# Two-layer recommender MLP with one-hot item head and sigmoid scores

A Trainium2 kernel in raw Bass, and a series of changes to it. Each change is traced through the code, then its result is given.

The 512 interactions are handled as four tiles of 128 rows. The GpSimd queue gathers user embeddings, item embeddings and the item's row of the head weights, which stands in for the one-hot product. For each tile the tensor engine transposes the embeddings, runs both layers in one of two `mlp_ps` banks, and accumulates a bias product and the hidden product in three of six `score_ps` banks. The vector engine applies the first ReLU and adds the gathered head row, the scalar engine copies the transposed embeddings, applies the second ReLU and the sigmoid, and the sync queue stores the result. Semaphores counted per tile and per 512-column block order the engines, and within the tensor engine matmuls start and complete in program order, as the Trainium skill states under "TensorE: Matmul & The Clock Gate".

## The reference

~~~python
import numpy as np
import jax
import jax.numpy as jnp
def _softmax(x, axis=-1):
    return jax.nn.softmax(x, axis=axis)
def _gelu(x):
    return jax.nn.gelu(x, approximate=True)
def _silu(x):
    return jax.nn.silu(x)
def _sigmoid(x):
    return jax.nn.sigmoid(x)
def _layernorm(x, axis=-1, eps=1e-05):
    m = jnp.mean(x, axis=axis, keepdims=True)
    v = jnp.var(x, axis=axis, keepdims=True)
    return (x - m) / jnp.sqrt(v + eps)
def _scatter_add(tgt, idx, src, axis=0):
    return tgt.at[idx].add(src)
def _segment_sum(src, seg, n):
    return jax.ops.segment_sum(src, seg, n)
kernel_name = 'mk_rec_standalone_d1_rec_r8_57d027'
def setup_inputs(seed: int=0):
    np.random.seed(seed)
    _w = jnp.asarray
    def _rec_inputs():
        import jax
        import jax.numpy as jnp
        _rk = jax.random.key(seed)
        r_interactions = jnp.stack([jax.random.randint(jax.random.fold_in(jax.random.fold_in(_rk, 1), 0), (512,), 1, 9997, jnp.int32), jax.random.randint(jax.random.fold_in(jax.random.fold_in(_rk, 1), 1), (512,), 7, 1250, jnp.int32)], axis=1)
        return r_interactions
    r_interactions = _rec_inputs()
    def _L0_rec_setup():
        import jax, jax.numpy as jnp
        import numpy as np
        NUM_USERS = 12500
        NUM_ITEMS = 1250
        USER_DIM = 32
        ITEM_DIM = 32
        H1 = 128
        H2 = 128
        BATCH = 512
        key = jax.random.key(seed)
        ks = jax.random.split(key, 10)
        interactions = jax.random.randint(ks[0], (BATCH, 2), 0, NUM_ITEMS, dtype=jnp.int64)
        users_emb_w = jax.random.normal(ks[1], (NUM_USERS, USER_DIM), dtype=jnp.float32)
        items_emb_w = jax.random.normal(ks[2], (NUM_ITEMS, ITEM_DIM), dtype=jnp.float32)
        d_in = USER_DIM + ITEM_DIM
        w1 = jax.random.normal(ks[3], (H1, d_in), dtype=jnp.float32) / np.sqrt(d_in)
        b1 = jnp.zeros((H1,), dtype=jnp.float32)
        w2 = jax.random.normal(ks[4], (H2, H1), dtype=jnp.float32) / np.sqrt(H1)
        b2 = jnp.zeros((H2,), dtype=jnp.float32)
        head_in = NUM_ITEMS + H2
        w_head = jax.random.normal(ks[5], (NUM_ITEMS, head_in), dtype=jnp.float32) / np.sqrt(head_in)
        b_head = jnp.zeros((NUM_ITEMS,), dtype=jnp.float32)
        return {'interactions': interactions, 'users_emb_w': users_emb_w, 'items_emb_w': items_emb_w, 'w1': w1, 'b1': b1, 'w2': w2, 'b2': b2, 'w_head': w_head, 'b_head': b_head}
    _L0_rec_all = _L0_rec_setup()
    _L0_rec_in = {k: v for k, v in _L0_rec_all.items() if k in ('users_emb_w', 'items_emb_w', 'w1', 'b1', 'w2', 'b2', 'w_head', 'b_head')}
    del _L0_rec_all
    return {'r_interactions': r_interactions, 'L0_rec_users_emb_w': _L0_rec_in['users_emb_w'], 'L0_rec_items_emb_w': _L0_rec_in['items_emb_w'], 'L0_rec_w1': _L0_rec_in['w1'], 'L0_rec_b1': _L0_rec_in['b1'], 'L0_rec_w2': _L0_rec_in['w2'], 'L0_rec_b2': _L0_rec_in['b2'], 'L0_rec_w_head': _L0_rec_in['w_head'], 'L0_rec_b_head': _L0_rec_in['b_head']}
def reference(r_interactions, L0_rec_users_emb_w, L0_rec_items_emb_w, L0_rec_w1, L0_rec_b1, L0_rec_w2, L0_rec_b2, L0_rec_w_head, L0_rec_b_head):
    import jax
    import jax.numpy as jnp
    def _L0_rec_ref(interactions, users_emb_w, items_emb_w, w1, b1, w2, b2, w_head, b_head):
        import jax, jax.numpy as jnp
        import numpy as np
        NUM_USERS = 12500
        NUM_ITEMS = 1250
        USER_DIM = 32
        ITEM_DIM = 32
        H1 = 128
        H2 = 128
        BATCH = 512
        users = interactions[:, 0]
        items = interactions[:, 1]
        all_embed = jnp.concatenate([users_emb_w[users], items_emb_w[items]], axis=1)
        h = jax.nn.relu(all_embed @ w1.T + b1)
        h = jax.nn.relu(h @ w2.T + b2)
        cross = jax.nn.one_hot(items, NUM_ITEMS, dtype=h.dtype)
        head_in = jnp.concatenate([cross, h], axis=1)
        return jax.nn.sigmoid(head_in @ w_head.T + b_head)
    y = _L0_rec_ref(r_interactions, L0_rec_users_emb_w, L0_rec_items_emb_w, L0_rec_w1, L0_rec_b1, L0_rec_w2, L0_rec_b2, L0_rec_w_head, L0_rec_b_head)
    return y
_drawn_inputs = setup_inputs
def setup_inputs(seed=0):
    import zlib
    import numpy as np
    out = dict(_drawn_inputs(seed))
    spreads = {'L0_rec_b1': (0.0, 0.8), 'L0_rec_b2': (0.0, 0.762), 'L0_rec_b_head': (0.0, 0.1)}
    factors = {}
    for name, (base, spread) in spreads.items():
        noise = np.random.default_rng([zlib.crc32(name.encode()), seed]).standard_normal(out[name].shape)
        drawn = base * np.exp(spread * noise) if base else spread * noise
        out[name] = jnp.asarray(drawn.astype(out[name].dtype))
    for name, factor in factors.items():
        out[name] = (out[name] * factor).astype(out[name].dtype)
    return out
~~~

## The kernel

This version passes the check below.

~~~python
from contextlib import ExitStack
import concourse.bass as bass
from concourse import mybir
ALU = mybir.AluOpType
ACT = mybir.ActivationFunctionType
F32 = mybir.dt.float32
BF16 = mybir.dt.bfloat16
I32 = mybir.dt.int32
P = 128
BANK = 512
WITH_ROW = 1
WARM_UPS = 12
DMA = 16
BIAS_PARTS = 3
def rec_scores_kernel(nc: bass.Bass, interactions: bass.AP, users_emb: bass.AP, items_emb: bass.AP, item_rows: bass.AP,
                      mlp_weights: bass.AP, head_h: bass.AP, b_head: bass.AP, out: bass.AP):
    B = interactions.shape[0]
    T = B // P
    DU = users_emb.shape[1]
    N = head_h.shape[1]
    DI = items_emb.shape[1]
    D = DU + DI
    H = head_h.shape[0]
    BP = b_head.shape[0]
    BC = b_head.shape[1]
    NB = -(-N // BANK)
    cols = [(c * BANK, min(N, (c + 1) * BANK)) for c in range(NB)]
    assert B % P == 0 and H == P and BP * BC == N
    with ExitStack() as ctx:
        def sb(name, shape, dt=F32):
            return ctx.enter_context(nc.sbuf_tensor(name, shape, dt))
        def psum(name, shape):
            return ctx.enter_context(nc.psum_tensor(name, shape, F32))
        def sem(name):
            return ctx.enter_context(nc.semaphore(name))
        index = sb("index", [P, T, 2], I32)
        rows = sb("rows", [P, T, D + N])
        scores = rows[:, :, D:D + N]
        early_emb = sb("early_emb", [P, T, D])
        probs = sb("probs", [P, T, N])
        mlp_w = sb("mlp_w", [P, 2 * H + 2])
        w1T = mlp_w[0:D, 0:H]
        w2T = mlp_w[:, H:2 * H]
        b1 = mlp_w[:, 2 * H:2 * H + 1]
        b2 = mlp_w[:, 2 * H + 1:2 * H + 2]
        head_w = sb("head_w", [H, N])
        bias_raw = sb("bias_raw", [BP, BC])
        bias_rest = sb("bias_rest", [BP, 2, BC])
        bias_part = sb("bias_part", [BP, BIAS_PARTS, BC], BF16)
        bias_rows = sb("bias_rows", [BIAS_PARTS, N], BF16)
        ones = sb("ones", [BIAS_PARTS, P], BF16)
        ident = sb("ident", [P, P])
        warm = sb("warm", [P, 1])
        embT = sb("embT", [D, 2, P])
        h1 = sb("h1", [H, 2, P])
        h2 = sb("h2", [H, 2, P])
        mlp_ps = psum("mlp_ps", [P, 2, BANK])
        score_ps = psum("score_ps", [P, 2 * NB, BANK])
        emb = [rows[:, t, 0:D] if t == WITH_ROW else early_emb[:, t, :] for t in range(T)]
        index_in = sem("index_in")
        weights_in = sem("weights_in")
        head_in = sem("head_in")
        bias_in = sem("bias_in")
        bias_rows_in = [sem(f"bias_rows_in{k}") for k in range(BIAS_PARTS)]
        users_in = [sem(f"users_in{t}") for t in range(T)]
        items_in = [sem(f"items_in{t}") for t in range(T)]
        rows_in = [sem(f"rows_in{t}") for t in range(T)]
        items_in[WITH_ROW] = rows_in[WITH_ROW]
        ident_step = sem("ident_step")
        ones_set = sem("ones_set")
        bias_step = sem("bias_step")
        turned = sem("turned")
        embT_set = sem("embT_set")
        layer1 = sem("layer1")
        h1_set = sem("h1_set")
        layer2 = sem("layer2")
        h2_set = sem("h2_set")
        scored = sem("scored")
        added = sem("added")
        probs_set = sem("probs_set")
        stored = sem("stored")
        out_rows = out.rearrange("(p t) n -> p t n", t=T)
        block = ctx.enter_context(nc.Block())
        @block.sync
        def _(sp):
            sp.dma_start(index[:, :, :], interactions.rearrange("(p t) k -> p t k", t=T)).then_inc(index_in, DMA)
            sp.dma_start(mlp_w[:, :], mlp_weights).then_inc(weights_in, DMA)
            for k in range(BIAS_PARTS):
                sp.wait_ge(bias_step, 1 + 2 * k)
                sp.dma_start(bias_rows[k:k + 1, :], bias_part[:, k, :]).then_inc(bias_rows_in[k], DMA)
            for t in range(T):
                for c, (a, b) in enumerate(cols):
                    sp.wait_ge(probs_set, NB * t + c + 1)
                    sp.dma_start(out_rows[:, t, a:b], probs[:, t, a:b]).then_inc(stored, DMA)
            sp.wait_ge(stored, DMA * T * NB)
        @block.gpsimd
        def _(pool):
            pool.memset(ident[:, :], 0.0).then_inc(ident_step, 1)
            pool.wait_ge(ident_step, 1)
            pool.affine_select(out=ident[:, :], in_=ident[:, :], compare_op=ALU.not_equal, fill=1.0,
                               base=0, pattern=[[-1, P]], channel_multiplier=1).then_inc(ident_step, 1)
            pool.wait_ge(index_in, DMA)
            def gather(out, table, t, which, landed):
                pool.indirect_dma_start(
                    out=out, out_offset=None, in_=table,
                    in_offset=bass.IndirectOffsetOnAxis(ap=index[:, t, which:which + 1], axis=0)).then_inc(landed, DMA)
            def users(t):
                gather(emb[t][:, 0:DU], users_emb, t, 0, users_in[t])
            def items(t):
                gather(emb[t][:, DU:D], items_emb, t, 1, items_in[t])
            def whole_rows(t):
                gather(rows[:, t, DU:D + N], item_rows, t, 1, rows_in[t])
            users(0)
            items(0)
            whole_rows(1)
            users(1)
            whole_rows(0)
            for t in range(2, T):
                users(t)
                items(t)
                whole_rows(t)
        @block.tensor
        def _(pe):
            def turn(t):
                pe.wait_ge(users_in[t], DMA)
                pe.wait_ge(items_in[t], DMA)
                pe.transpose(mlp_ps[0:D, t % 2, 0:P], emb[t], ident[:, :]).then_inc(turned, 1)
            def first(t):
                pe.wait_ge(embT_set, t + 1)
                pe.matmul(mlp_ps[:, t % 2, 0:P], w1T, embT[:, t % 2, :], start=True, stop=True).then_inc(layer1, 1)
            def second(t):
                pe.wait_ge(h1_set, t + 1)
                pe.matmul(mlp_ps[:, t % 2, 0:P], w2T, h1[:, t % 2, :], start=True, stop=True).then_inc(layer2, 1)
            def bias(t, c):
                a, b = cols[c]
                if t >= 2:
                    pe.wait_ge(added, NB * (t - 2) + c + 1)
                pe.matmul(score_ps[:, NB * (t % 2) + c, 0:b - a], ones[:, :], bias_rows[:, a:b],
                          start=True, stop=False)
            def score(t, c):
                a, b = cols[c]
                if c == 0:
                    pe.wait_ge(h2_set, t + 1)
                pe.matmul(score_ps[:, NB * (t % 2) + c, 0:b - a], h2[:, t % 2, :], head_w[:, a:b],
                          start=False, stop=True).then_inc(scored, 1)
            def keep_warm(n):
                for _ in range(n):
                    pe.matmul(score_ps[:, 2 * NB - 1, 0:P], ident[:, :], ident[:, :], start=True, stop=True)
            pe.wait_ge(ident_step, 2)
            keep_warm(WARM_UPS)
            pe.wait_ge(weights_in, DMA)
            turn(0)
            keep_warm(1)
            pe.wait_ge(ones_set, 1)
            for k in range(BIAS_PARTS):
                pe.wait_ge(bias_rows_in[k], DMA)
            bias(0, 0)
            bias(0, 1)
            first(0)
            keep_warm(2)
            bias(0, 2)
            bias(1, 0)
            second(0)
            keep_warm(2)
            bias(1, 1)
            bias(1, 2)
            turn(1)
            pe.wait_ge(head_in, DMA)
            for t in range(T):
                if t >= 2:
                    bias(t, 0)
                score(t, 0)
                if t + 1 < T:
                    first(t + 1)
                if t >= 2:
                    bias(t, 1)
                score(t, 1)
                if t + 1 < T:
                    second(t + 1)
                if t >= 2:
                    bias(t, 2)
                score(t, 2)
                if t + 2 < T:
                    turn(t + 2)
        @block.vector
        def _(dve):
            dve.memset(ones[:, :], 1.0).then_inc(ones_set, 1)
            dve.wait_ge(bias_in, DMA)
            rest = bias_raw[:, :]
            for k in range(BIAS_PARTS):
                dve.tensor_copy(bias_part[:, k, :], rest).then_inc(bias_step, 1)
                if k < BIAS_PARTS - 1:
                    dve.wait_ge(bias_step, 2 * k + 1)
                    dve.tensor_tensor(bias_rest[:, k, :], rest, bias_part[:, k, :], ALU.subtract).then_inc(bias_step, 1)
                    dve.wait_ge(bias_step, 2 * k + 2)
                    rest = bias_rest[:, k, :]
            def relu1(t):
                dve.wait_ge(layer1, t + 1)
                dve.tensor_scalar(h1[:, t % 2, :], mlp_ps[:, t % 2, 0:P], b1, 0.0, ALU.add, ALU.max).then_inc(h1_set, 1)
            def add(t, c):
                a, b = cols[c]
                dve.wait_ge(scored, NB * t + c + 1)
                dve.tensor_tensor(scores[:, t, a:b], score_ps[:, NB * (t % 2) + c, 0:b - a],
                                  scores[:, t, a:b], ALU.add).then_inc(added, 1)
            dve.wait_ge(weights_in, DMA)
            relu1(0)
            for t in range(T):
                if t + 1 < T:
                    relu1(t + 1)
                dve.wait_ge(rows_in[t], DMA)
                for c in range(NB):
                    add(t, c)
        @block.scalar
        def _(act):
            act.dma_start(bias_raw[:, :], b_head).then_inc(bias_in, DMA)
            act.dma_start(head_w[:, :], head_h).then_inc(head_in, DMA)
            act.wait_ge(ident_step, 2)
            act.activation(warm[:, :], ident[:, 0:1], ACT.Sigmoid)
            def copy_embT(t):
                act.wait_ge(turned, t + 1)
                act.activation(embT[:, t % 2, :], mlp_ps[0:D, t % 2, 0:P], ACT.Copy).then_inc(embT_set, 1)
            def relu2(t):
                act.wait_ge(layer2, t + 1)
                act.activation(h2[:, t % 2, :], mlp_ps[:, t % 2, 0:P], ACT.Relu, bias=b2).then_inc(h2_set, 1)
            def sigmoid(t, c):
                a, b = cols[c]
                act.wait_ge(added, NB * t + c + 1)
                act.activation(probs[:, t, a:b], scores[:, t, a:b], ACT.Sigmoid).then_inc(probs_set, 1)
            act.wait_ge(weights_in, DMA)
            copy_embT(0)
            relu2(0)
            copy_embT(1)
            for t in range(T):
                if t + 1 < T:
                    relu2(t + 1)
                if t + 2 < T:
                    copy_embT(t + 2)
                for c in range(NB):
                    sigmoid(t, c)
def kernel(r_interactions, L0_rec_users_emb_w, L0_rec_items_emb_w, L0_rec_w1, L0_rec_b1, L0_rec_w2, L0_rec_b2,
           L0_rec_w_head, L0_rec_b_head):
    import numpy as np
    import concourse.bacc as bacc
    from concourse.bass_utils import run_bass_kernel_spmd
    n_items = L0_rec_items_emb_w.shape[0]
    hidden, d_in = L0_rec_w1.shape
    headT = np.ascontiguousarray(np.transpose(L0_rec_w_head))
    item_rows = np.concatenate([L0_rec_items_emb_w, headT[0:n_items]], axis=1)
    mlp_weights = np.zeros((hidden, 2 * hidden + 2), dtype=L0_rec_w1.dtype)
    mlp_weights[0:d_in, 0:hidden] = np.transpose(L0_rec_w1)
    mlp_weights[:, hidden:2 * hidden] = np.transpose(L0_rec_w2)
    mlp_weights[:, 2 * hidden] = L0_rec_b1
    mlp_weights[:, 2 * hidden + 1] = L0_rec_b2
    spread = max(p for p in range(1, 129) if n_items % p == 0)
    arrays = {
        "interactions": np.ascontiguousarray(r_interactions),
        "users_emb": np.ascontiguousarray(L0_rec_users_emb_w),
        "items_emb": np.ascontiguousarray(L0_rec_items_emb_w),
        "item_rows": np.ascontiguousarray(item_rows),
        "mlp_weights": mlp_weights,
        "head_h": np.ascontiguousarray(headT[n_items:]),
        "b_head": np.ascontiguousarray(np.reshape(L0_rec_b_head, (spread, n_items // spread))),
    }
    nc = bacc.Bacc("TRN2", target_bir_lowering=False, num_devices=1)
    args = [nc.dram_tensor(name, a.shape, mybir.dt.from_np(a.dtype), kind="ExternalInput").ap()
            for name, a in arrays.items()]
    out = nc.dram_tensor("item_probs", (r_interactions.shape[0], n_items), F32, kind="ExternalOutput").ap()
    rec_scores_kernel(nc, *args, out)
    ran = run_bass_kernel_spmd(nc, [arrays], core_ids=[0])
    return ran.results[0]["item_probs"]
~~~

## The check

Each version is built for the chip and then run in the instruction-level simulator with its race detector on. The run must end, and the outputs must be finite and agree with the reference within bounds. A version can fail by a data race (a PSUM bank conflict among them), a semaphore race, a deadlock, NaN or inf, wrong values, a read of memory that it has not written, or a refusal by the build. The simulator fills memory that was never written with NaN and refuses most reads of bytes that still belong to an earlier tile.

## Change 1, to the kernel above

~~~diff
--- before.py
+++ after.py
@@ -9,7 +9,7 @@
 P = 128
 BANK = 512
 WITH_ROW = 1
-WARM_UPS = 12
+WARM_UPS = 11
 DMA = 16
 BIAS_PARTS = 3
 def rec_scores_kernel(nc: bass.Bass, interactions: bass.AP, users_emb: bass.AP, items_emb: bass.AP, item_rows: bass.AP,
@@ -143,25 +143,20 @@
                     pe.wait_ge(h2_set, t + 1)
                 pe.matmul(score_ps[:, NB * (t % 2) + c, 0:b - a], h2[:, t % 2, :], head_w[:, a:b],
                           start=False, stop=True).then_inc(scored, 1)
-            def keep_warm(n):
-                for _ in range(n):
-                    pe.matmul(score_ps[:, 2 * NB - 1, 0:P], ident[:, :], ident[:, :], start=True, stop=True)
             pe.wait_ge(ident_step, 2)
-            keep_warm(WARM_UPS)
+            for _ in range(WARM_UPS):
+                pe.matmul(mlp_ps[:, 1, 0:P], ident[:, :], ident[:, :], start=True, stop=True)
             pe.wait_ge(weights_in, DMA)
             turn(0)
-            keep_warm(1)
             pe.wait_ge(ones_set, 1)
             for k in range(BIAS_PARTS):
                 pe.wait_ge(bias_rows_in[k], DMA)
             bias(0, 0)
             bias(0, 1)
             first(0)
-            keep_warm(2)
             bias(0, 2)
             bias(1, 0)
             second(0)
-            keep_warm(2)
             bias(1, 1)
             bias(1, 2)
             turn(1)
@@ -230,13 +225,15 @@
             copy_embT(0)
             relu2(0)
             copy_embT(1)
-            for t in range(T):
-                if t + 1 < T:
-                    relu2(t + 1)
+            relu2(1)
+            for t in range(T):
+                sigmoid(t, 0)
+                sigmoid(t, 1)
                 if t + 2 < T:
                     copy_embT(t + 2)
-                for c in range(NB):
-                    sigmoid(t, c)
+                sigmoid(t, 2)
+                if t + 2 < T:
+                    relu2(t + 2)
 def kernel(r_interactions, L0_rec_users_emb_w, L0_rec_items_emb_w, L0_rec_w1, L0_rec_b1, L0_rec_w2, L0_rec_b2,
            L0_rec_w_head, L0_rec_b_head):
     import numpy as np
~~~

The change sends 11 warm-up matmuls into `mlp_ps`, drops the `keep_warm` calls between the first matmuls, and reorders the scalar engine's `relu2`, `copy_embT` and `sigmoid` calls. Two things are to be checked: whether every wait in the new scalar order can be met without work queued behind it, and whether the warm-up results in `mlp_ps[:, 1, 0:P]` are overwritten before anything reads that bank.

`probs_set` is waited on only by the sync queue, so no other compute engine needs a `sigmoid`. `relu2(1)` waits for `layer2` at 2; `second(1)` needs `copy_embT(1)`, which is ahead of it, and `relu1(1)`, which precedes every add. `sigmoid(t, c)` needs `added` at 3t + c + 1, from score (t, c) and `relu1(t + 1)`, whose inputs come from scalar calls already issued. `copy_embT(t + 2)` needs `turn(t + 2)`, placed after `score(t, 2)`, with `relu2(t)` done. `relu2(t + 2)` needs `second(t + 2)`, whose `copy_embT(t + 2)` stands two calls earlier. Every wait points backwards in the scalar queue.

The 11 warm-ups write bank 1 of `mlp_ps`. `copy_embT(1)` is the bank's first reader: it waits for `turned` at 2 and reads partitions 0 to 63, which `turn(1)` has replaced. `first(1)` then writes all 128 partitions with `start=True` before `relu1(1)` reads them at `layer1` 2. By "TensorE: Matmul & The Clock Gate" of the Trainium skill these matmuls complete in program order, so no warm-up lands late.

Verdict: it passes the check.

Result: the version passed the check.

## Change 2, on top of change 1

~~~diff
--- before.py
+++ after.py
@@ -8,11 +8,10 @@
 I32 = mybir.dt.int32
 P = 128
 BANK = 512
-WITH_ROW = 1
-WARM_UPS = 11
+WARM_UPS = 16
 DMA = 16
 BIAS_PARTS = 3
-def rec_scores_kernel(nc: bass.Bass, interactions: bass.AP, users_emb: bass.AP, items_emb: bass.AP, item_rows: bass.AP,
+def rec_scores_kernel(nc: bass.Bass, interactions: bass.AP, users_emb: bass.AP, items_emb: bass.AP, head_items: bass.AP,
                       mlp_weights: bass.AP, head_h: bass.AP, b_head: bass.AP, out: bass.AP):
     B = interactions.shape[0]
     T = B // P
@@ -34,9 +33,8 @@
         def sem(name):
             return ctx.enter_context(nc.semaphore(name))
         index = sb("index", [P, T, 2], I32)
-        rows = sb("rows", [P, T, D + N])
-        scores = rows[:, :, D:D + N]
-        early_emb = sb("early_emb", [P, T, D])
+        emb = sb("emb", [P, T, D])
+        scores = sb("scores", [P, T, N])
         probs = sb("probs", [P, T, N])
         mlp_w = sb("mlp_w", [P, 2 * H + 2])
         w1T = mlp_w[0:D, 0:H]
@@ -56,7 +54,6 @@
         h2 = sb("h2", [H, 2, P])
         mlp_ps = psum("mlp_ps", [P, 2, BANK])
         score_ps = psum("score_ps", [P, 2 * NB, BANK])
-        emb = [rows[:, t, 0:D] if t == WITH_ROW else early_emb[:, t, :] for t in range(T)]
         index_in = sem("index_in")
         weights_in = sem("weights_in")
         head_in = sem("head_in")
@@ -64,8 +61,7 @@
         bias_rows_in = [sem(f"bias_rows_in{k}") for k in range(BIAS_PARTS)]
         users_in = [sem(f"users_in{t}") for t in range(T)]
         items_in = [sem(f"items_in{t}") for t in range(T)]
-        rows_in = [sem(f"rows_in{t}") for t in range(T)]
-        items_in[WITH_ROW] = rows_in[WITH_ROW]
+        heads_in = [sem(f"heads_in{t}") for t in range(T)]
         ident_step = sem("ident_step")
         ones_set = sem("ones_set")
         bias_step = sem("bias_step")
@@ -104,27 +100,23 @@
                 pool.indirect_dma_start(
                     out=out, out_offset=None, in_=table,
                     in_offset=bass.IndirectOffsetOnAxis(ap=index[:, t, which:which + 1], axis=0)).then_inc(landed, DMA)
-            def users(t):
-                gather(emb[t][:, 0:DU], users_emb, t, 0, users_in[t])
-            def items(t):
-                gather(emb[t][:, DU:D], items_emb, t, 1, items_in[t])
-            def whole_rows(t):
-                gather(rows[:, t, DU:D + N], item_rows, t, 1, rows_in[t])
-            users(0)
-            items(0)
-            whole_rows(1)
-            users(1)
-            whole_rows(0)
-            for t in range(2, T):
-                users(t)
-                items(t)
-                whole_rows(t)
+            def embeddings(t):
+                gather(emb[:, t, 0:DU], users_emb, t, 0, users_in[t])
+                gather(emb[:, t, DU:D], items_emb, t, 1, items_in[t])
+            def head_rows(t):
+                gather(scores[:, t, :], head_items, t, 1, heads_in[t])
+            embeddings(0)
+            embeddings(1)
+            for t in range(T):
+                head_rows(t)
+                if t + 2 < T:
+                    embeddings(t + 2)
         @block.tensor
         def _(pe):
             def turn(t):
                 pe.wait_ge(users_in[t], DMA)
                 pe.wait_ge(items_in[t], DMA)
-                pe.transpose(mlp_ps[0:D, t % 2, 0:P], emb[t], ident[:, :]).then_inc(turned, 1)
+                pe.transpose(mlp_ps[0:D, t % 2, 0:P], emb[:, t, :], ident[:, :]).then_inc(turned, 1)
             def first(t):
                 pe.wait_ge(embT_set, t + 1)
                 pe.matmul(mlp_ps[:, t % 2, 0:P], w1T, embT[:, t % 2, :], start=True, stop=True).then_inc(layer1, 1)
@@ -199,12 +191,13 @@
                                   scores[:, t, a:b], ALU.add).then_inc(added, 1)
             dve.wait_ge(weights_in, DMA)
             relu1(0)
-            for t in range(T):
-                if t + 1 < T:
-                    relu1(t + 1)
-                dve.wait_ge(rows_in[t], DMA)
+            relu1(1)
+            for t in range(T):
+                dve.wait_ge(heads_in[t], DMA)
                 for c in range(NB):
                     add(t, c)
+                if t + 2 < T:
+                    relu1(t + 2)
         @block.scalar
         def _(act):
             act.dma_start(bias_raw[:, :], b_head).then_inc(bias_in, DMA)
@@ -225,15 +218,13 @@
             copy_embT(0)
             relu2(0)
             copy_embT(1)
-            relu2(1)
-            for t in range(T):
-                sigmoid(t, 0)
-                sigmoid(t, 1)
+            for t in range(T):
+                if t + 1 < T:
+                    relu2(t + 1)
                 if t + 2 < T:
                     copy_embT(t + 2)
-                sigmoid(t, 2)
-                if t + 2 < T:
-                    relu2(t + 2)
+                for c in range(NB):
+                    sigmoid(t, c)
 def kernel(r_interactions, L0_rec_users_emb_w, L0_rec_items_emb_w, L0_rec_w1, L0_rec_b1, L0_rec_w2, L0_rec_b2,
            L0_rec_w_head, L0_rec_b_head):
     import numpy as np
@@ -242,7 +233,6 @@
     n_items = L0_rec_items_emb_w.shape[0]
     hidden, d_in = L0_rec_w1.shape
     headT = np.ascontiguousarray(np.transpose(L0_rec_w_head))
-    item_rows = np.concatenate([L0_rec_items_emb_w, headT[0:n_items]], axis=1)
     mlp_weights = np.zeros((hidden, 2 * hidden + 2), dtype=L0_rec_w1.dtype)
     mlp_weights[0:d_in, 0:hidden] = np.transpose(L0_rec_w1)
     mlp_weights[:, hidden:2 * hidden] = np.transpose(L0_rec_w2)
@@ -253,7 +243,7 @@
         "interactions": np.ascontiguousarray(r_interactions),
         "users_emb": np.ascontiguousarray(L0_rec_users_emb_w),
         "items_emb": np.ascontiguousarray(L0_rec_items_emb_w),
-        "item_rows": np.ascontiguousarray(item_rows),
+        "head_items": np.ascontiguousarray(headT[0:n_items]),
         "mlp_weights": mlp_weights,
         "head_h": np.ascontiguousarray(headT[n_items:]),
         "b_head": np.ascontiguousarray(np.reshape(L0_rec_b_head, (spread, n_items // spread))),
~~~

The change gathers embeddings and head rows into separate buffers, `emb` and `scores`, writes the vector loop with `relu1(t + 2)` behind the adds of tile `t`, which is the same order as before, restores the earlier scalar order and issues 16 warm-ups. Two things are to be checked: whether the waits among `relu1`, `relu2`, `second` and `add` form no cycle, and whether `users_in`, `items_in` and `heads_in` cover every gathered byte before its first reader.

The vector queue issues `relu1(0)`, `relu1(1)`, then the adds of tile t and `relu1(t + 2)`. In scalar trip t, `relu2(t + 1)` needs `second(t + 1)`, which needs `relu1(t + 1)`. For t = 0 that one precedes all adds. For t = 1 it is `relu1(2)`, behind `add(0, 2)`, which waits for `scored` at 3 and `heads_in[0]`. `relu1(2)` itself needs `first(2)`, hence `relu2(1)` and `copy_embT(2)`, both in scalar trip 0. For t = 2, `relu1(3)` follows `add(1, 2)`, and `first(3)` also needs `added` at 1 through `bias(2, 0)`. No add waits for a `sigmoid`, so the chain always runs back to earlier work.

Each gather has its own semaphore, raised by 16. `users_in[t]` covers `emb` columns 0 to 31 and `items_in[t]` columns 32 to 63; `turn(t)` waits for both at 16. `heads_in[t]` covers all 1250 columns of `scores[:, t, :]`, and the `head_items` rows are 1250 wide. The vector engine waits for it before `add(t, 0)`, and `sigmoid` reads only after `added`.

Verdict: it passes the check.

Result: the version passed the check.

## Change 3, on top of change 2

~~~diff
--- before.py
+++ after.py
@@ -218,13 +218,15 @@
             copy_embT(0)
             relu2(0)
             copy_embT(1)
-            for t in range(T):
-                if t + 1 < T:
-                    relu2(t + 1)
+            relu2(1)
+            for t in range(T):
+                sigmoid(t, 0)
+                sigmoid(t, 1)
                 if t + 2 < T:
                     copy_embT(t + 2)
-                for c in range(NB):
-                    sigmoid(t, c)
+                sigmoid(t, 2)
+                if t + 2 < T:
+                    relu2(t + 2)
 def kernel(r_interactions, L0_rec_users_emb_w, L0_rec_items_emb_w, L0_rec_w1, L0_rec_b1, L0_rec_w2, L0_rec_b2,
            L0_rec_w_head, L0_rec_b_head):
     import numpy as np
@@ -233,6 +235,7 @@
     n_items = L0_rec_items_emb_w.shape[0]
     hidden, d_in = L0_rec_w1.shape
     headT = np.ascontiguousarray(np.transpose(L0_rec_w_head))
+    item_rows = np.concatenate([L0_rec_items_emb_w, headT[0:n_items]], axis=1)
     mlp_weights = np.zeros((hidden, 2 * hidden + 2), dtype=L0_rec_w1.dtype)
     mlp_weights[0:d_in, 0:hidden] = np.transpose(L0_rec_w1)
     mlp_weights[:, hidden:2 * hidden] = np.transpose(L0_rec_w2)
@@ -243,7 +246,7 @@
         "interactions": np.ascontiguousarray(r_interactions),
         "users_emb": np.ascontiguousarray(L0_rec_users_emb_w),
         "items_emb": np.ascontiguousarray(L0_rec_items_emb_w),
-        "head_items": np.ascontiguousarray(headT[0:n_items]),
+        "item_rows": np.ascontiguousarray(item_rows),
         "mlp_weights": mlp_weights,
         "head_h": np.ascontiguousarray(headT[n_items:]),
         "b_head": np.ascontiguousarray(np.reshape(L0_rec_b_head, (spread, n_items // spread))),
~~~

The change interleaves `copy_embT(t + 2)` and `relu2(t + 2)` with the `sigmoid` calls of tile `t`, and has the host pass the joined `item_rows` array where `head_items` was passed. Two things are to be checked: whether every scalar wait in the new order can be met, and whether the table that `head_rows` gathers from has rows matching `scores[:, t, :]` in width and content.

The scalar queue runs `relu2(1)` before its loop; `second(1)` needs `relu1(1)`, which precedes every add. `sigmoid(t, c)` needs `added` at 3t + c + 1, from scores that use `relu2(t)`, already issued. `copy_embT(t + 2)` needs `turn(t + 2)`, after `score(t, 2)`. `relu2(t + 2)` needs `relu1(t + 2)`, queued behind `add(t, 2)`, and `first(t + 2)`, fed by that `copy_embT`. Each wait rests on earlier calls, so the queue drains.

The joined array has 32 + 1250 = 1282 columns, embedding first, and reaches the parameter `head_items` by position. `head_rows` gathers into `scores[:, t, :]`, 1250 floats per partition, starting with the first entry of the indexed row. Columns 0 to 31 of `scores` receive the item embedding, and column j from 32 on receives head column j - 32. Head columns 1218 to 1249 are left out.

`add(t, 0)` then adds an embedding of unit spread where a weight of scale 0.027 belongs, so the first 32 logits of every output row are off by amounts with a spread near one. The remaining columns get the weight of another output column.

Verdict: it gives wrong values.

Result: the version gave wrong values.

~~~text
output 0 (512, 1250): relative error 6.868e-02 (under 2e-2 is asked for); farthest at (41, 21): 0.05296330899000168 for 0.6430633068084717
~~~
